# A change to a kernel

A Trainium2 kernel in raw Bass. Each change is traced through the code before it is run; then its result is given, and at the end why.

## The inputs

The reference program's inputs, by name, type and shape:

~~~text
L0_attn_x: float32 [4, 1024, 256]
L0_attn_w_attn: float32 [256, 768]
L0_attn_w_proj: float32 [256, 256]
L0_ffn_wqkv: float32 [2, 256, 1536]
L0_ffn_q_scale: float32 [2, 64]
L0_ffn_k_scale: float32 [2, 64]
L0_ffn_wo: float32 [2, 512, 256]
L0_ffn_ln_g: float32 [2, 256]
L0_ffn_ln_b: float32 [2, 256]
L0_ffn_w1: float32 [2, 256, 1364]
L0_ffn_b1: float32 [2, 1364]
L0_ffn_w2: float32 [2, 682, 256]
L0_ffn_b2: float32 [2, 256]
L1_attn_Wq: float32 [256, 256]
L1_attn_bq: float32 [256]
L1_attn_Wk: float32 [256, 256]
L1_attn_bk: float32 [256]
L1_attn_Wv: float32 [256, 256]
L1_attn_bv: float32 [256]
L1_attn_Wu: float32 [256, 256]
L1_attn_bu: float32 [256]
L1_attn_Wo: float32 [256, 256]
L1_attn_bo: float32 [256]
L1_attn_ln_w: float32 [256]
L1_attn_ln_b: float32 [256]
L1_ffn_W1: float32 [1024, 256]
L1_ffn_b1: float32 [1024]
L1_ffn_W2: float32 [256, 1024]
L1_ffn_b2: float32 [256]
~~~

## The kernel

This version passes the check below. Parts that the changes do not touch are left out, as marked.

~~~python
from contextlib import ExitStack
import numpy as np
import concourse.bass as bass
from concourse import mybir
F32 = mybir.dt.float32
F32R = mybir.dt.float32r
BF16 = mybir.dt.bfloat16
ALU = mybir.AluOpType
ACT = mybir.ActivationFunctionType
AX = mybir.AxisListType
P = 128
B, N, D = 4, 1024, 256
TB = N // P
NT = B * TB
KD = D // P
DEPTH = 2
NRUN = 2 * DEPTH
HEADS, DH = 8, 64
# ... lines 19 to 23 left out
TAILG = 64
U = 4
NIT = NT // U
GRP = NIT
SCALE = 8.0
BIG = 3.0e38
W1_MAIN = (CH - 1) * P
W1_PIECES = ((W1_MAIN, HID, W1_MAIN), (0, 0, W1_MAIN), (2 * W1_MAIN, W1_MAIN, HTAIL), (2 * W1_MAIN + TAILG, HID + W1_MAIN, HTAIL))
KW = 192
H0, D0 = 16, 16
VA = D0 + 1
# ... lines 35 to 37 left out
RING = 4
LAST0 = (CH - 1) * GRP * NRUN
OFF = 16
PAIRS = [(0, 4), (1, 5), (2, 6), (3, 7)]
NG = len(PAIRS)
def shape_constants():
    f = np.float32
    half = np.arange(0, DH, 2, dtype=f)
# ... lines 46 to 58 left out
    HP = P // 2
    lo = q < HP
# ... lines 61 to 68 left out
    bd = np.zeros((P, 4, VA), f)
# ... lines 70 to 74 left out
MI, MC, MB, MD, MK = 0, P, 2 * P, 2 * P + 4 * VA, 3 * P + 4 * VA
MISC = MK + NT
def build(nc, a, out):
    ctx = ExitStack()
    with ctx:
        scope = [ctx]
        def sb(name, shape, dt=F32):
            return scope[-1].enter_context(nc.sbuf_tensor(name, shape, dt))
        def sem(name):
            return ctx.enter_context(nc.semaphore(name))
# ... lines 85 to 88 left out
        bank = [ctx.enter_context(nc.psum_tensor(f"bank{i}", [P, 512], F32)) for i in range(8)]
        X = sb("X", [P, NT, D])
        Y = sb("Y", [P, NT, D])
        scope.append(ExitStack())
        raw = sb("raw", [P, 3072])
        raw2 = sb("raw2", [P, KD * FF])
# ... lines 95 to 99 left out
        identf = misc[:, MI:MI + P]
# ... lines 101 to 105 left out
        mhalf = sb("mhalf", [P, 16])
        eps = sb("eps", [P, TB])
# ... lines 108 to 110 left out
        vec = sb("vec", [P, 32])
# ... lines 112 to 116 left out
        st, mv, rv = stats[0], meanvar[0], rstd[0]
# ... lines 118 to 120 left out
        Vleft = [[sb(f"V{n}{i}", [P, INNER]) for n in ("lo", "hi")] for i in range(2)]
        s_raw, s_raw2, s_small = sem("raw"), sem("raw2"), sem("small")
        s_prepA, s_prepB, s_prepV, s_prepP = sem("prepA"), sem("prepB"), sem("prepV"), sem("prepP")
# ... lines 124 to 136 left out
        nm = [sb(f"nmax{i}", [P, HEADS]) for i in range(2)]
# ... lines 138 to 190 left out
        wg_h, wg_l = sb("wgate_hi", [P, 5 * KD * D], F32R), sb("wgate_lo", [P, 5 * KD * D], F32R)
        wgate2 = sb("wgate_o", [P, KD * D])
        sb("kept_bias_rows", [P, 2 * D])
        wgate1 = sb("wgate", [P, 4 * KD * D])
        rows = rot[:, :, :, :].rearrange("p a t d -> p (a t d)")
        def gate_weight(x, i, n=1):
            return x[:, KD * D * i:KD * D * (i + n)].rearrange("p (k n) -> p k n", k=KD)
        wkv, wqg, wug, wog = (gate_weight(x, i, n) for x, i, n in ((wgate1, 0, 2), (wgate1, 2, 1), (wgate1, 3, 1), (wgate2, 0, 1)))
# ... lines 199 to 219 stand in the diff
        s_stb = sem("s_stb")
        s_vs = [sem(f"s_vs{i}") for i in range(U)]
        s_x = [sem(f"s_x{i}") for i in range(2)]
        s_passed = ctx.enter_context(nc.semaphore("s_passed"))
        s_peHT, s_acHT, s_dvHT, s_peV, s_acV, s_plRN = sem("s_peHT"), sem("s_acHT"), sem("s_dvHT"), sem("s_peV"), sem("s_acV"), sem("s_plRN")
        s_peQK, s_acSQ, s_dvRT, s_dvSS, s_plAD, s_peKT, s_acKT = ([sem(f"{x}{j}") for j in "qk"] for x in ("s_peQK", "s_acSQ", "s_dvRT", "s_dvSS", "s_plAD", "s_peKT", "s_acKT"))
        s_dvQN = sem("s_dvQN")
        s_peS, s_dvMX, s_acEX, s_plPN, s_pePT, s_acPT = ([sem(f"{x}{g}") for g in range(NG)] for x in ("s_peS", "s_dvMX", "s_acEX", "s_plPN", "s_pePT", "s_acPT"))
        s_pePV, s_dvRS = ([sem(f"{x}{h}") for h in range(2)] for x in ("s_pePV", "s_dvRS"))
# ... lines 229 to 231 left out
        s_dvHL, s_peW2, s_dvYB, s_peHF, s_sHB, s_mdvY = sem("s_dvHL"), sem("s_peW2"), sem("s_dvYB"), sem("s_peHF"), sem("s_sHB"), sem("s_mdvY")
        s_lndvST, s_lndvAG, s_lnplRV, s_lndvXN, s_lnsST = sem("s_lndvST"), sem("s_lndvAG"), sem("s_lnplRV"), sem("s_lndvXN"), sem("s_lnsST")
        z_dvST, z_dvAG, z_plRV, z_dvXN, z_peTR, z_acHT = sem("z_dvST"), sem("z_dvAG"), sem("z_plRV"), sem("z_dvXN"), sem("z_peTR"), sem("z_acHT")
        z_dvHT, z_peQK, z_peV, z_acRL, z_acEX, z_dvQK = sem("z_dvHT"), sem("z_peQK"), sem("z_peV"), sem("z_acRL"), sem("z_acEX"), sem("z_dvQK")
        z_acV, z_peTQ, z_acTQ, z_peAT, z_dvAT, z_peNU = sem("z_acV"), sem("z_peTQ"), sem("z_acTQ"), sem("z_peAT"), sem("z_dvAT"), sem("z_peNU")
        z_peDL, z_acSC, z_acCY, z_dvDN, z_dvRC, z_dvY = sem("z_peDL"), sem("z_acSC"), sem("z_acCY"), sem("z_dvDN"), sem("z_dvRC"), sem("z_dvY")
        z_peTY, z_acTY, z_dvTY, z_pePR, z_dvX, z_plMG = sem("z_peTY"), sem("z_acTY"), sem("z_dvTY"), sem("z_pePR"), sem("z_dvX"), sem("z_plMG")
        z_dvYS, z_dvYA, z_plYR, z_dvYN = sem("z_dvYS"), sem("z_dvYA"), sem("z_plYR"), sem("z_dvYN")
        z_peTK, z_acTK, z_peYB = sem("z_peTK"), sem("z_acTK"), sem("z_peYB")
# ... lines 241 to 247 stand in the diff
                      s_peHT, s_acHT, s_dvHT, s_peV, s_acV, s_plRN, *s_peQK, *s_acSQ, *s_dvRT, *s_dvSS, *s_plAD, s_dvQN, *s_peKT,
                      *s_acKT, *s_peS, *s_dvMX, *s_acEX, *s_plPN, *s_pePT, *s_acPT, *s_pePV, *s_dvRS,
                      s_acOT, s_dvOT, s_peWO, s_dvY, s_plM0, s_dvST, s_dvAG, s_plRV, s_dvXN, s_peTR, s_acHI, s_dvLO,
                      s_dvGH, s_peG, s_peA, s_acU, s_dvHD, s_xxHH, s_acHH, s_dvHL, s_peW2, s_dvYB, s_peHF, s_sHB, s_mdvY,
                      z_dvST, z_dvAG, z_plRV, z_dvXN, z_peTR, z_acHT,
# ... lines 253 to 259 stand in the diff
            need = {}
            cnt = {}
            def inside(T):
                return not isinstance(T, int) or 0 <= T < NT
            def loop(n, body):
                with e.Fori(0, n) as i:
                    body(i)
            def three(o, lh, ll, rh, rl, start, stop):
                e.matmul(o, lh, rh, start=start, stop=False)
                e.matmul(o, lh, rl, start=False, stop=False)
                return e.matmul(o, ll, rh, start=False, stop=stop)
# ... lines 271 to 321 left out
                def half(u, j):
                    return qk[u % 2][:, j * INNER:(j + 1) * INNER]
# ... lines 324 to 489 left out
                def tr(n):
                    G = G0 + n
                    e.wait_ge(s_dvXN, U * G + U + OFF)
                    e.wait_ge(s_dvLO, 2 * G + OFF)
                    for k in range(KD):
                        for u in range(U):
                            i = e.transpose(bank[k][:, u * P:(u + 1) * P], Xn[:, u, k * P:(k + 1) * P], identf)
                        i.then_inc(s_peTR, 1)
# ... lines 498 to 702 left out
                def pr(T, u):
                    e.wait_ge(z_dvTY, T + 1 + OFF)
                    proj(bank[3][:, 0:D], yTh, yTl, wp_h, wp_l, 0, D).then_inc(z_pePR, 1)
# ... lines 706 to 740 left out
            def loads_gate():
# ... lines 742 to 744 left out
                for dst, name in ((bkv[:, 0:D], 'bk'), (bkv[:, D:2 * D], 'bv'), (burow, 'bu'), (lnw, 'ln_w'), (lnb, 'ln_b'), (borow, 'bo')):
                    prep['raw2'] += 16
                prep['small'] += 16
            def gated_attention():
                e.wait_ge(s_raw, prep['raw'] + OFF)
                e.wait_ge(s_raw2, prep['raw2'] + OFF)
                e.wait_ge(s_small, prep['small'] + OFF)
# ... lines 752 to 855 stand in the diff
            for c in range(2):
                for l in range(DEPTH):
                    run = DEPTH * c + l
                    more = l + 1 < DEPTH
                    following = (lambda: loads_A(l + 1)) if more else loads_lin if c == 0 else loads_F
                    if run == 0:
                        e.wait_ge(s_small, prep['small'] + OFF)
# ... lines 863 to 875 left out
        def scalar_program(e):
# ... lines 877 to 881 left out
            def loop(n, body):
                with e.Fori(0, n) as i:
                    body(i)
# ... lines 885 to 918 left out
                def half(u, j):
                    return qk[u % 2][:, j * INNER:(j + 1) * INNER]
# ... lines 921 to 1043 left out
            def ffn(pas, cb, l0, final=False, next_loads=None, more=False):
# ... lines 1045 to 1047 left out
                def tr(n, par):
                    G = G0 + n
                    behind = ternary and isinstance(n, int) and n == GRP
                    e.wait_ge(s_peG, cb + nch * (n - 1) + OFF)
                    for k in range(KD):
                        e.wait_ge(s_peTR, 2 * G + k + 1 + OFF)
                        if l0 and not behind:
                            e.activation(gF[k][:, :], bank[k][:, :], ACT.Identity, bias=vec[:, 4 + k:5 + k], scale=vec[:, k:k + 1]).then_inc(s_acHI, 1)
                        else:
                            e.activation(gTh[par][:, k, :], bank[k][:, :], ACT.Copy).then_inc(s_acHI, 1)
# ... lines 1058 to 1091 left out
                def group(n, par):
                    first = isinstance(n, int) and n == 0
                    final_ = isinstance(n, int) and n == GRP - 1
                    for c in range(nch):
# ... lines 1096 to 1098 left out
                        if ternary and first and c == 2:
                            e.wait_ge(s_raw, cnt['raw'] + OFF)
                            size(raw[:, 0:CF * D], 0)
                        if ternary and first and c == 4:
                            e.wait_ge(s_raw2, cnt['raw2'] + OFF)
                            e.wait_ge(s_prepA, cnt['A'] + 1 + OFF)
                            size(raw2[:, 0:KD * FF], 1)
                        if joined and first and c == 3:
# ... lines 1107 to 1112 stand in the diff
                    e.wait_ge(s_small, prep['small'] + OFF)
                if not joined:
                    tr(0, 0)
                if l0:
                    prep_w2(pas)
# ... lines 1118 to 1195 left out
            def loads_gate():
                prep['raw'] += 32
                for dst, name in ((wqg, 'L1_attn_Wq'), (wug, 'L1_attn_Wu'), (wog, 'L1_attn_Wo')):
                    prep['raw'] += 16
                for dst, name in ((bkv[:, 0:D], 'bk'), (bkv[:, D:2 * D], 'bv'), (burow, 'bu'), (lnw, 'ln_w'), (lnb, 'ln_b'), (borow, 'bo')):
# ... lines 1201 to 1255 stand in the diff
                for l in range(DEPTH):
                    run = DEPTH * c + l
                    more = l + 1 < DEPTH
                    following = (lambda: loads_A(l + 1)) if more else loads_lin if c == 0 else loads_F
# ... lines 1260 to 1271 left out
        def vector_program(e):
# ... lines 1273 to 1277 left out
            def loop(n, body):
                with e.Fori(0, n) as i:
                    body(i)
            def flat(ap):
                return ap.rearrange('p a c -> p (a c)')
            def tile(buf, T):
                return flat(buf[:, bass.ds(T, 1), :])
# ... lines 1285 to 1359 left out
                def half(u, j):
                    return qk[u % 2][:, j * INNER:(j + 1) * INNER]
# ... lines 1362 to 1533 left out
            def ffn(pas, cb, l0, final=False, next_loads=None, more=False, follow=None):
# ... lines 1535 to 1544 left out
                def tr(n, par):
                    G = G0 + n
                    for k in range(KD):
                        hi, lo = gTh[par][:, k, :], gTl[par][:, k, :]
                        e.wait_ge(s_acHI, 2 * G + k + 1 + OFF)
                        full = bank[k]
                        if l0:
                            full = gF[k]
                            e.tensor_copy(hi, full[:, :]).then_inc(s_dvGH, 1)
                            e.wait_ge(s_dvGH, 2 * G + k + 1 + OFF)
                        e.tensor_tensor(lo, full[:, :], hi.bitcast(F32), ALU.subtract).then_inc(s_dvLO, 1)
# ... lines 1556 to 1622 left out
                def gated_group(n, par):
                    first = isinstance(n, int) and n == 0
                    more = not (isinstance(n, int) and n == GRP - 1)
# ... lines 1626 to 1646 left out
                def relu_group(n, par, pending=None):
                    first = isinstance(n, int) and n == 0
# ... lines 1649 to 1654 stand in the diff
                            ffn_stats(pas, l0, n + 1, 0, 2)
                        if c == 1 and more:
                            ffn_stats(pas, l0, n + 1, 2, U)
                        if c == 3 and more:
                            norm_rows(n + 1)
                        if c == 5 and more:
# ... lines 1661 to 1743 left out
                def y_(T, u):
                    e.wait_ge(z_dvRC, T + 1 + OFF)
                    e.tensor_tensor(y0[:, :].rearrange('p (h d) -> p h d', h=H0), heads32()[:, :, 0:D0], rc[:, :].unsqueeze(2).to_broadcast([P, H0, D0]), ALU.mult).then_inc(z_dvY, 1)
# ... lines 1747 to 1749 left out
                def pr(T, u):
                    e.wait_ge(z_pePR, T + 1 + OFF)
                    e.tensor_tensor(tile(X, T), bank[3][:, 0:D], tile(X, T), ALU.add).then_inc(z_dvX, 1)
# ... lines 1753 to 1813 left out
            def loads_gate():
                prep['raw'] += 32
                for dst, name in ((wqg, 'L1_attn_Wq'), (wug, 'L1_attn_Wu'), (wog, 'L1_attn_Wo')):
                    prep['raw'] += 16
                for dst, name in ((bkv[:, 0:D], 'bk'), (bkv[:, D:2 * D], 'bv'), (burow, 'bu'), (lnw, 'ln_w'), (lnb, 'ln_b'), (borow, 'bo')):
# ... lines 1819 to 1943 stand in the diff
            for c in range(2):
                for l in range(DEPTH):
                    run = DEPTH * c + l
                    more = l + 1 < DEPTH
                    following = (lambda: loads_A(l + 1)) if more else loads_lin if c == 0 else loads_F
# ... lines 1949 to 1969 left out
        def gpsimd_program(e):
# ... lines 1971 to 1975 left out
            def loop(n, body):
                with e.Fori(0, n) as i:
                    body(i)
            def flat(ap):
                return ap.rearrange('p a c -> p (a c)')
            def tile(buf, T):
                return flat(buf[:, bass.ds(T, 1), :])
# ... lines 1983 to 2041 left out
                def half(u, j):
                    return qk[u % 2][:, j * INNER:(j + 1) * INNER]
# ... lines 2044 to 2189 left out
            def linear_attention():
# ... lines 2191 to 2207 left out
                def rv_(T, u):
                    r = u % 2
                    e.wait_ge(z_dvAG, T + 1 + OFF)
                    e.tensor_tensor(rv0[:, r:r + 1], mv0[:, r, 1:2], eps[:, 0:1], ALU.add).then_inc(z_plRV, 1)
                    e.wait_ge(z_plRV, 2 * T + 1 + OFF)
                    e.tensor_tensor(rv0[:, r:r + 1], rv0[:, r:r + 1], mhalf[:, 0:1], ALU.pow).then_inc(z_plRV, 1)
# ... lines 2214 to 2219 left out
                def slot(T, u):
                    if inside(T + 2):
                        rv_(T + 2, (u + 2) % TB)
                    if inside(T + 3):
                        mg(T + 3, (u + 3) % TB)
                    if inside(T - 2):
                        yr_(T - 2, (u - 2) % TB)
                    if isinstance(T, int) and 2 <= T < 8:
                        if T == 2:
                            e.wait_ge(s_small, prep['small'] + OFF)
                        rotary(T - 2)
# ... lines 2231 to 2242 left out
            def loads_gate():
# ... lines 2244 to 2246 left out
                for dst, name in ((bkv[:, 0:D], 'bk'), (bkv[:, D:2 * D], 'bv'), (burow, 'bu'), (lnw, 'ln_w'), (lnb, 'ln_b'), (borow, 'bo')):
                    prep['raw2'] += 16
                prep['small'] += 16
            def gated_attention():
                e.wait_ge(s_raw, prep['raw'] + OFF)
                e.wait_ge(s_raw2, prep['raw2'] + OFF)
# ... lines 2253 to 2290 stand in the diff
                for l in range(DEPTH):
                    run = DEPTH * c + l
                    more = l + 1 < DEPTH
                    following = (lambda: loads_A(l + 1)) if more else loads_lin if c == 0 else loads_F
# ... lines 2295 to 2311 left out
        def sync_program(e):
# ... lines 2313 to 2316 left out
            def loop(n, body):
                with e.Fori(0, n) as i:
                    body(i)
            def flat(ap):
                return ap.rearrange('p a c -> p (a c)')
            def tile(buf, T):
                return flat(buf[:, bass.ds(T, 1), :])
# ... lines 2324 to 2385 left out
                def slot(T, u):
                    if inside(T + 4):
                        ld(run, T + 4, (u + 4) % U)
                    if inside(T - 1):
                        vs_(T - 1, (u - 1) % U)
                    if inside(T - 3):
                        wo_(run, T - 3, (u - 3) % U)
# ... lines 2393 to 2511 left out
                def slot(T, u):
                    if inside(T - 3):
                        y_norm(T - 3, (u - 3) % U)
# ... lines 2515 to 2612 left out
~~~

## The check

Each version is built for the chip and then run in the instruction-level simulator with its race detector on. The run must end, and the outputs must be finite and agree with the reference within bounds. A version can fail by a data race, a semaphore race, a deadlock, NaN or inf, wrong values, a read of memory that it has not written, or a refusal by the build. The simulator fills memory that was never written with NaN and refuses most reads of bytes that still belong to an earlier tile.

## Change 1, to the kernel above

~~~diff
--- before.py
+++ after.py
@@ -199,21 +199,20 @@
         wkv2, wqg2, wug2, wog2 = ((gate_weight(wg_h, i, n), gate_weight(wg_l, i, n)) for i, n in ((0, 2), (2, 1), (3, 1), (4, 1)))
         bkv = rows[:, 0:2 * D]
         burow, lnw, lnb, borow = (rows[:, D * i:D * (i + 1)] for i in (2, 3, 4, 5))
-        Xn1 = [sb(f"lny{i}", [P, D]) for i in range(2)]
-        st1, mv1, rv1 = sb("st1", [P, TB, 6]), sb("mv1", [P, TB, 2]), sb("rv1", [P, TB])
-        st2, mv2, rv2 = sb("st2", [P, TB, 6]), sb("mv2", [P, TB, 2]), sb("rv2", [P, TB])
-        h1h, h1l = sb("h1T_hi", [P, KD, TB * P], F32R), sb("h1T_lo", [P, KD, TB * P], F32R)
+        h1h, h1l = sb("h1T_hi", [P, KD, 2 * U * P], F32R), sb("h1T_lo", [P, KD, 2 * U * P], F32R)
         kvb = [sb(f"kv{i}", [P, 2 * D]) for i in range(2)]
         kb = [sb(f"krelu{i}", [P, D]) for i in range(2)]
-        ab, sg, ng = sb("kv_abs", [P, D]), sb("kv_sign", [P, D]), sb("kv_neg", [P, D])
-        kvm = sb("kvm", [P, D])
-        q1 = Y[:, TB:2 * TB, :].rearrange("p t c -> p (t c)").rearrange("p (k x) -> p k x", k=KD)
-        oA = Y[:, 0:TB, :]
-        us = [sb(f"u{i}", [P, D]) for i in range(2)]
+        y1 = [sb(f"y1_{i}", [P, D]) for i in range(2)]
+        Xn1 = [sb(f"lny{i}", [P, D]) for i in range(2)]
+        st1, mv1, rv1, nm1 = sb("st1", [P, 2 * U, 6]), sb("mv1", [P, 2 * U, 2]), sb("rv1", [P, 2 * U]), sb("nm1", [P, 2 * U])
+        st2, mv2, rv2, nm2 = sb("st2", [P, 2, 6]), sb("mv2", [P, 2, 2]), sb("rv2", [P, 2]), sb("nm2", [P, 2])
+        kvm = [sb(f"kvm{i}", [P, D]) for i in range(2)]
+        up, dn1, pos, neg = sb("kv_up", [P, D]), sb("kv_down", [P, D]), sb("kv_pos", [P, D]), sb("kv_neg", [P, D])
         o1 = [sb(f"o1_{i}", [P, D]) for i in range(2)]
-        y1 = [sb(f"y1_{i}", [P, D]) for i in range(2)]
         y1h = [sb(f"y1T_hi{i}", [P, D], F32R) for i in range(2)]
         y1l = [sb(f"y1T_lo{i}", [P, D], F32R) for i in range(2)]
+        us = Y[:, 0:2 * TB, :]
+        q1 = Y[:, 2 * TB:4 * TB, :].rearrange("p t c -> p (t c)").rearrange("p (k x) -> p k x", k=KD)
         scope.pop().close()
         s_ld = [sem(f"s_ld{i}") for i in range(U)]
         s_st = [sem(f"s_st{i}") for i in range(U)]
@@ -241,7 +240,7 @@
         s_acHH = sem("s_acHH")
         g_peKV, g_dvKV, g_acK, g_peKK, g_dvC, g_peQ = sem("g_peKV"), sem("g_dvKV"), sem("g_acK"), sem("g_peKK"), sem("g_dvC"), sem("g_peQ")
         g_acQ, g_peO, g_dvS2, g_dvA2, g_acO, g_plR2 = sem("g_acQ"), sem("g_peO"), sem("g_dvS2"), sem("g_dvA2"), sem("g_acO"), sem("g_plR2")
-        g_peU, g_dvO, g_plO, g_dvU = sem("g_peU"), sem("g_dvO"), sem("g_plO"), sem("g_dvU")
+        g_peU, g_acXN, g_plO, g_dvU = sem("g_peU"), sem("g_acXN"), sem("g_plO"), sem("g_dvU")
         g_plBO = sem("g_plBO")
         everything = [s_prepV, *s_x, s_raw, s_lndvST, s_lndvAG, s_lnplRV, s_lndvXN, s_lnsST, s_prepA, s_prepB, s_small, s_raw2,
                       *s_ld, s_prepP, s_stb, *s_vs, *s_st,
@@ -253,7 +252,7 @@
                       z_dvHT, z_peQK, z_peV, z_acRL, z_acEX, z_dvQK, z_acV, z_peTQ, z_acTQ, z_peAT, z_dvAT, z_peNU,
                       z_peDL, z_acSC, z_acCY, z_dvDN, z_dvRC, z_dvY, z_peTY, z_acTY, z_dvTY, z_pePR, z_dvX, z_plMG,
                       z_dvYS, z_dvYA, z_plYR, z_dvYN, z_peTK, z_acTK, z_peYB, g_peKV, g_dvKV,
-                      g_acK, g_peKK, g_dvC, g_peQ, g_acQ, g_peO, g_dvS2, g_dvA2, g_acO, g_plR2, g_peU, g_dvO, g_plO,
+                      g_acK, g_peKK, g_dvC, g_peQ, g_acQ, g_peO, g_dvS2, g_dvA2, g_acO, g_plR2, g_peU, g_acXN, g_plO,
                       g_dvU, g_plBO]
         def tensor_program(e):
             prep = {'raw': 0, 'raw2': 0, 'small': 0, 'A': 0, 'B': 0, 'V': 0, 'P': 0}
@@ -752,104 +751,93 @@
                 prep['A'] += 1
                 prep['V'] += 1
                 e.wait_ge(s_prepV, prep['V'] + OFF)
-                NCL = 8
-                def tr(b, t):
-                    T = TB * b + t
-                    e.wait_ge(z_dvXN, NT + T + 1 + OFF)
+                LAG1 = TB + 2
+                NCL = 6
+                def ring(T):
+                    return slice(T % (2 * U) * P, T % (2 * U) * P + P)
+                def is_tile(T):
+                    return 0 <= T < NT
+                SLOTS = range(-2, NT + LAG1 + 4)
+                def tr(T):
+                    e.wait_ge(g_acXN, T + 1 + OFF)
                     e.wait_ge(z_dvHT, NT + T + OFF)
-                    e.wait_ge(z_dvTY, NT + TB * b + OFF)
+                    e.wait_ge(z_dvTY, NT + max(0, T - LAG1 - 3) + OFF)
                     for k in range(KD):
-                        i = e.transpose(bank[0][:, k * P:(k + 1) * P], Xn1[t % 2][:, k * P:(k + 1) * P], identf)
+                        i = e.transpose(bank[0][:, k * P:(k + 1) * P], Xn1[T % 2][:, k * P:(k + 1) * P], identf)
                     i.then_inc(z_peTR, 1)
-                def of_tile(o, t, w):
+                def of_tile(o, T, w):
                     for k in range(KD):
-                        x = (slice(None), k, slice(t * P, (t + 1) * P))
+                        x = (slice(None), k, ring(T))
                         i = three(o, h1h[x], h1l[x], w[0][:, k, :], w[1][:, k, :], k == 0, k == KD - 1)
                     return i
-                def kv(b, t):
-                    T = TB * b + t
-                    o = bank[1 + t % 2]
+                def kv(T):
                     e.wait_ge(z_dvHT, NT + T + 1 + OFF)
                     e.wait_ge(g_dvKV, T - 1 + OFF)
-                    e.wait_ge(z_dvX, NT + TB * b + OFF)
-                    of_tile(o[:, :], t, wkv2).then_inc(g_peKV, 1)
-                def kk(b, t):
-                    T = TB * b + t
+                    of_tile(bank[1 + T % 2][:, :], T, wkv2).then_inc(g_peKV, 1)
+                def kk(T):
+                    b, t = T // TB, T % TB
                     e.wait_ge(g_acK, T + 1 + OFF)
                     if t == 0:
                         e.wait_ge(g_dvC, NCL * b + OFF)
                     for x in range(KD):
                         c = slice(x * P, (x + 1) * P)
-                        i = e.matmul(bank[3][:, c], kb[t % 2][:, c], kvb[t % 2][:, D + x * P:D + (x + 1) * P], start=t == 0 and x == 0, stop=t == TB - 1 and x == KD - 1, skip_group_check=True)
+                        i = e.matmul(bank[3][:, c], kb[T % 2][:, c], kvb[T % 2][:, D + x * P:D + (x + 1) * P], start=t == 0 and x == 0, stop=t == TB - 1 and x == KD - 1, skip_group_check=True)
                     i.then_inc(g_peKK, 1)
-                def q(b):
-                    for i in range(4):
-                        c, hf = (i // 2, i % 2)
-                        w = slice(hf * 512, (hf + 1) * 512)
-                        o = bank[4 + i % 2]
-                        e.wait_ge(g_acQ, 4 * b + i - 1 + OFF)
-                        e.wait_ge(g_dvU, TB * b + OFF)
-                        for k in range(KD):
-                            wc = (slice(None), k, slice(c * P, (c + 1) * P))
-                            ins = three(o[:, :], wqg2[0][wc], wqg2[1][wc], h1h[:, k, w], h1l[:, k, w], k == 0, k == KD - 1)
-                        ins.then_inc(g_peQ, 1)
-                def out_(b, t):
-                    T = TB * b + t
-                    o = bank[6 + t % 2][:, 0:D]
-                    e.wait_ge(g_acQ, 4 * b + 4 + OFF)
-                    e.wait_ge(g_dvC, NCL * b + NCL + OFF)
+                def q(g, c):
+                    w = slice(g % 2 * U * P, (g % 2 + 1) * U * P)
+                    e.wait_ge(z_dvHT, NT + U * (g + 1) + OFF)
+                    e.wait_ge(g_acQ, 2 * g + c + OFF)
+                    for k in range(KD):
+                        wc = (slice(None), k, slice(c * P, (c + 1) * P))
+                        i = three(bank[4][:, :], wqg2[0][wc], wqg2[1][wc], h1h[:, k, w], h1l[:, k, w], k == 0, k == KD - 1)
+                    i.then_inc(g_peQ, 1)
+                def u_(T):
+                    e.wait_ge(g_dvU, T + OFF)
+                    e.wait_ge(z_dvX, NT + max(0, T - LAG1 - 3) + OFF)
+                    of_tile(bank[5][:, 0:D], T, wug2).then_inc(g_peU, 1)
+                def out_(T):
+                    x0 = T % (2 * TB) * P
+                    e.wait_ge(g_acQ, 2 * (T // U) + 2 + OFF)
+                    e.wait_ge(g_dvC, NCL * (T // TB) + NCL + OFF)
                     e.wait_ge(g_acO, T - 1 + OFF)
                     for x in range(KD):
-                        i = e.matmul(o[:, x * P:(x + 1) * P], q1[:, x, t * P:(t + 1) * P], kvm[:, x * P:(x + 1) * P], start=True, stop=True)
+                        c = slice(x * P, (x + 1) * P)
+                        i = e.matmul(bank[6 + T % 2][:, c], q1[:, x, x0:x0 + P], kvm[T // TB % 2][:, c], start=True, stop=True)
                     i.then_inc(g_peO, 1)
-                def u_(b, t):
-                    T = TB * b + t
-                    r = t % 2
-                    o = bank[4 + r][:, 0:D]
-                    e.wait_ge(g_dvU, T - 1 + OFF)
-                    e.wait_ge(g_acQ, 4 * b + 4 + OFF)
-                    of_tile(o, t, wug2).then_inc(g_peU, 1)
-                def y_(b, t):
-                    T = TB * b + t
-                    r = t % 2
+                def y_(T):
                     e.wait_ge(z_dvY, NT + T + 1 + OFF)
-                    e.wait_ge(z_dvHT, NT + TB * b + TB + OFF)
                     e.wait_ge(z_dvTY, NT + T + OFF)
+                    e.wait_ge(z_dvHT, NT + min(NT, T + LAG1 + 4) + OFF)
                     for k in range(KD):
-                        i = e.transpose(bank[0][:, k * P:(k + 1) * P], y1[r][:, k * P:(k + 1) * P], identf)
+                        i = e.transpose(bank[0][:, k * P:(k + 1) * P], y1[T % 2][:, k * P:(k + 1) * P], identf)
                     i.then_inc(z_peTY, 1)
-                def pr(b, t):
-                    T = TB * b + t
-                    r = t % 2
-                    o = bank[1 + r][:, 0:D]
+                def pr(T):
                     e.wait_ge(z_dvTY, NT + T + 1 + OFF)
-                    e.wait_ge(g_dvKV, TB * b + TB + OFF)
-                    e.wait_ge(z_dvX, NT + T - 1 + OFF)
+                    e.wait_ge(z_dvX, NT + T + OFF)
+                    e.wait_ge(g_dvU, min(NT, T + LAG1 + 4) + OFF)
                     for k in range(KD):
                         lt = slice(k * P, (k + 1) * P)
-                        i = three(o, y1h[r][:, lt], y1l[r][:, lt], wog2[0][:, k, :], wog2[1][:, k, :], k == 0, k == KD - 1)
+                        i = three(bank[5][:, 0:D], y1h[T % 2][:, lt], y1l[T % 2][:, lt], wog2[0][:, k, :], wog2[1][:, k, :], k == 0, k == KD - 1)
                     i.then_inc(z_pePR, 1)
-                def batch(b, last):
-                    tr(b, 0)
-                    for t in range(TB):
-                        if t + 1 < TB:
-                            tr(b, t + 1)
-                        kv(b, t)
-                        if t > 0:
-                            kk(b, t - 1)
-                    kk(b, TB - 1)
-                    q(b)
-                    for t in range(TB):
-                        out_(b, t)
-                    for t in range(TB + 3):
-                        if 1 <= t <= TB:
-                            y_(b, t - 1)
-                        if t < TB:
-                            u_(b, t)
-                        if 2 <= t < TB + 2:
-                            pr(b, t - 2)
-                loop(B - 1, lambda b: batch(b, False))
-                batch(B - 1, True)
+                def slot(T):
+                    if is_tile(T + 1):
+                        tr(T + 1)
+                    if is_tile(T - LAG1):
+                        out_(T - LAG1)
+                    if is_tile(T):
+                        kv(T)
+                    if is_tile(T - LAG1 - 2):
+                        y_(T - LAG1 - 2)
+                    if is_tile(T):
+                        u_(T)
+                    if is_tile(T - 1):
+                        kk(T - 1)
+                    if T % 2 == 0 and 4 <= T < NT + 4:
+                        q(T // U - 1, T % U // 2)
+                    if is_tile(T - LAG1 - 3):
+                        pr(T - LAG1 - 3)
+                for T in SLOTS:
+                    slot(T)
                 e.wait_ge(z_dvX, NT + NT + OFF)
             loads_A(0)
             first_rest = ffn(NRUN, CH * GRP * NRUN, False)
@@ -1107,6 +1095,15 @@
                             turned(CF - 1, bank[3])
                         if c == TRAT and (ternary or not final_):
                             tr(n + 1, 1 - par)
+                        if joined and final_ and c == 1:
+                            e.wait_ge(s_raw, prep['raw'] + OFF)
+                            e.wait_ge(s_raw2, prep['raw2'] + OFF)
+                            e.wait_ge(s_small, prep['small'] + OFF)
+                            e.activation(wg_h[:, 0:2 * KD * D], wgate1[:, 0:2 * KD * D], ACT.Copy)
+                        if joined and final_ and c == 2:
+                            e.activation(wg_h[:, 2 * KD * D:4 * KD * D], wgate1[:, 2 * KD * D:], ACT.Copy)
+                        if joined and final_ and c == 3:
+                            e.activation(wg_h[:, 4 * KD * D:], wgate2[:, :], ACT.Copy).then_inc(s_prepA, 1)
                 if joined:
                     e.wait_ge(s_small, cnt['small'] + OFF)
                 elif l0:
@@ -1201,55 +1198,58 @@
                     prep['raw2'] += 16
                 prep['small'] += 16
             def gated_attention():
-                e.wait_ge(s_raw, prep['raw'] + OFF)
-                e.wait_ge(s_raw2, prep['raw2'] + OFF)
-                e.wait_ge(s_small, prep['small'] + OFF)
-                e.activation(wg_h[:, 0:4 * KD * D], wgate1[:, :], ACT.Copy)
-                e.activation(wg_h[:, 4 * KD * D:], wgate2[:, :], ACT.Copy).then_inc(s_prepA, 1)
                 prep['A'] += 1
                 prep['V'] += 1
-                def tr(b, t):
-                    T = TB * b + t
+                LAG1 = TB + 2
+                NCL = 6
+                def ring(T):
+                    return slice(T % (2 * U) * P, T % (2 * U) * P + P)
+                def is_tile(T):
+                    return 0 <= T < NT
+                SLOTS = range(-2, NT + LAG1 + 4)
+                def xn(T):
+                    x = T % (2 * U)
+                    e.wait_ge(z_plRV, 2 * NT + 4 * (T // U) + 4 + OFF)
+                    e.wait_ge(z_peTR, NT + T - 1 + OFF)
+                    e.activation(Xn1[T % 2][:, :], X[:, T, :], ACT.Identity, bias=nm1[:, x:x + 1], scale=rv1[:, x:x + 1]).then_inc(g_acXN, 1)
+                def hi(T):
                     e.wait_ge(z_peTR, NT + T + 1 + OFF)
-                    e.activation(h1h[:, :, t * P:(t + 1) * P], bank[0][:, 0:D].rearrange('p (k x) -> p k x', k=KD), ACT.Copy).then_inc(z_acHT, 1)
-                def kv(b, t):
-                    T = TB * b + t
+                    e.wait_ge(g_peQ, 2 * (T // U - 1) + OFF)
+                    e.activation(h1h[:, :, ring(T)], bank[0][:, 0:D].rearrange('p (k x) -> p k x', k=KD), ACT.Copy).then_inc(z_acHT, 1)
+                def k_(T):
                     e.wait_ge(g_dvKV, T + 1 + OFF)
                     e.wait_ge(g_peKK, T - 1 + OFF)
-                    e.activation(kb[t % 2][:, :], kvb[t % 2][:, 0:D], ACT.Relu).then_inc(g_acK, 1)
-                def q(b):
-                    for i in range(4):
-                        c, hf = (i // 2, i % 2)
-                        w = slice(hf * 512, (hf + 1) * 512)
-                        o = bank[4 + i % 2]
-                        e.wait_ge(g_peQ, 4 * b + i + 1 + OFF)
-                        e.activation(q1[:, c, w], o[:, :], ACT.Relu, bias=vec[:, c:c + 1]).then_inc(g_acQ, 1)
-                def out_(b, t):
-                    T = TB * b + t
-                    o = bank[6 + t % 2][:, 0:D]
-                    e.wait_ge(g_dvS2, T + 1 + OFF)
-                    e.wait_ge(g_dvO, TB * b + OFF)
-                    e.activation(oA[:, t, :], o, ACT.Copy).then_inc(g_acO, 1)
-                def y_(b, t):
-                    T = TB * b + t
-                    r = t % 2
+                    e.activation(kb[T % 2][:, :], kvb[T % 2][:, 0:D], ACT.Relu).then_inc(g_acK, 1)
+                def q(g, c):
+                    x0 = U * g % (2 * TB) * P
+                    e.wait_ge(g_peQ, 2 * g + c + 1 + OFF)
+                    if g >= U:
+                        e.wait_ge(g_peO, U * (g - 3) + OFF)
+                    e.activation(q1[:, c, x0:x0 + U * P], bank[4][:, :], ACT.Relu, bias=vec[:, c:c + 1]).then_inc(g_acQ, 1)
+                def o_(T):
+                    x = T % 2
+                    e.wait_ge(g_plR2, 4 * T + 4 + OFF)
+                    e.wait_ge(z_dvY, NT + T - 1 + OFF)
+                    e.activation(o1[x][:, :], bank[6 + T % 2][:, 0:D], ACT.Identity, bias=nm2[:, x:x + 1], scale=rv2[:, x:x + 1]).then_inc(g_acO, 1)
+                def y_(T):
                     e.wait_ge(z_peTY, NT + T + 1 + OFF)
                     e.wait_ge(z_pePR, NT + T - 1 + OFF)
-                    e.activation(y1h[r][:, :], bank[0][:, 0:D], ACT.Copy).then_inc(z_acTY, 1)
-                def batch(b, last):
-                    tr(b, 0)
-                    for t in range(TB):
-                        if t + 1 < TB:
-                            tr(b, t + 1)
-                        kv(b, t)
-                    q(b)
-                    for t in range(TB):
-                        out_(b, t)
-                    for t in range(TB + 3):
-                        if 1 <= t <= TB:
-                            y_(b, t - 1)
-                loop(B - 1, lambda b: batch(b, False))
-                batch(B - 1, True)
+                    e.activation(y1h[T % 2][:, :], bank[0][:, 0:D], ACT.Copy).then_inc(z_acTY, 1)
+                def slot(T):
+                    if is_tile(T + 1):
+                        hi(T + 1)
+                    if is_tile(T + 2):
+                        xn(T + 2)
+                    if T % 2 == 1 and 5 <= T < NT + 4:
+                        q(T // U - 1, T % U // 2)
+                    if is_tile(T):
+                        k_(T)
+                    if is_tile(T - LAG1 - 2):
+                        y_(T - LAG1 - 2)
+                    if is_tile(T - LAG1):
+                        o_(T - LAG1)
+                for T in SLOTS:
+                    slot(T)
                 e.wait_ge(z_dvX, NT + NT + OFF)
             loads_A(0)
             for c in range(2):
@@ -1649,6 +1649,12 @@
                     more = not (isinstance(n, int) and n == GRP - 1)
                     for c in range(CF):
                         relu_piece(n, c)
+                        if pas == NRUN and not more and 3 <= c < 5:
+                            e.wait_ge(s_prepA, prep['A'] + 1 + OFF)
+                            x = slice((c - 3) * 2 * KD * D, (c - 2) * 2 * KD * D)
+                            e.tensor_tensor(wg_l[:, x], wgate1[:, x], wg_h[:, x].bitcast(F32), ALU.subtract)
+                        if pas == NRUN and not more and c == 5:
+                            e.tensor_tensor(wg_l[:, 4 * KD * D:], wgate2[:, :], wg_h[:, 4 * KD * D:].bitcast(F32), ALU.subtract).then_inc(s_prepV, 1)
                         if pending and c == 0:
                             pending()
                         if c == 0 and more:
@@ -1819,125 +1825,93 @@
                     prep['raw2'] += 16
                 prep['small'] += 16
             def gated_attention():
-                e.wait_ge(s_raw, prep['raw'] + OFF)
-                e.wait_ge(s_raw2, prep['raw2'] + OFF)
-                e.wait_ge(s_small, prep['small'] + OFF)
                 prep['A'] += 1
-                e.wait_ge(s_prepA, prep['A'] + OFF)
-                e.tensor_tensor(wg_l[:, 0:4 * KD * D], wgate1[:, :], wg_h[:, 0:4 * KD * D].bitcast(F32), ALU.subtract)
-                e.tensor_tensor(wg_l[:, 4 * KD * D:], wgate2[:, :], wg_h[:, 4 * KD * D:].bitcast(F32), ALU.subtract).then_inc(s_prepV, 1)
                 prep['V'] += 1
                 bd = misc[:, MD:MD + P]
-                NCL = 8
-                def ln1(b):
-                    for t in range(TB):
-                        i = e.bn_stats(st1[:, t, :], tile(X, TB * b + t))
+                LAG1 = TB + 2
+                NCL = 6
+                def ring(T):
+                    return slice(T % (2 * U) * P, T % (2 * U) * P + P)
+                def is_tile(T):
+                    return 0 <= T < NT
+                SLOTS = range(-2, NT + LAG1 + 4)
+                def stats1(g):
+                    if g >= 2:
+                        e.wait_ge(z_plRV, 2 * NT + 4 * (g - 1) + OFF)
+                    for T in range(U * g, U * (g + 1)):
+                        i = e.bn_stats(st1[:, T % (2 * U), :], X[:, T, :])
                     i.then_inc(z_dvST, 1)
-                    e.wait_ge(z_dvST, NT + b + 1 + OFF)
-                    e.sem_inc(s_passed, 1)
-                    for t in range(TB):
-                        i = e.bn_aggr(mv1[:, t, :], st1[:, t, :])
+                    e.wait_ge(z_dvST, NT + g + 1 + OFF)
+                    for T in range(U * g, U * (g + 1)):
+                        i = e.bn_aggr(mv1[:, T % (2 * U), :], st1[:, T % (2 * U), :])
                     i.then_inc(z_dvAG, 1)
-                def ln2(b, t):
-                    T = TB * b + t
-                    e.wait_ge(z_plRV, 2 * NT + 2 * b + 2 + OFF)
-                    e.wait_ge(z_peTR, NT + T - 1 + OFF)
-                    e.tensor_scalar(Xn1[t % 2][:, :], tile(X, T), mv1[:, t, 0:1], rv1[:, t:t + 1], ALU.subtract, ALU.mult).then_inc(z_dvXN, 1)
-                def tr(b, t):
-                    T = TB * b + t
+                def lo(T):
                     e.wait_ge(z_acHT, NT + T + 1 + OFF)
-                    e.tensor_tensor(h1l[:, :, t * P:(t + 1) * P], bank[0][:, 0:D].rearrange('p (k x) -> p k x', k=KD), h1h[:, :, t * P:(t + 1) * P].bitcast(F32), ALU.subtract).then_inc(z_dvHT, 1)
-                def kv(b, t):
-                    T = TB * b + t
-                    o = bank[1 + t % 2]
+                    e.tensor_tensor(h1l[:, :, ring(T)], bank[0][:, 0:D].rearrange('p (k x) -> p k x', k=KD), h1h[:, :, ring(T)].bitcast(F32), ALU.subtract).then_inc(z_dvHT, 1)
+                def kv(T):
                     e.wait_ge(g_peKV, T + 1 + OFF)
                     e.wait_ge(g_peKK, T - 1 + OFF)
-                    e.tensor_tensor(kvb[t % 2][:, :], o[:, :], bkv, ALU.add).then_inc(g_dvKV, 1)
+                    e.tensor_tensor(kvb[T % 2][:, :], bank[1 + T % 2][:, :], bkv, ALU.add).then_inc(g_dvKV, 1)
+                def u_(T):
+                    e.wait_ge(g_peU, T + 1 + OFF)
+                    e.tensor_tensor(us[:, T % (2 * TB), :], bank[5][:, 0:D], burow, ALU.add).then_inc(g_dvU, 1)
                 def clamp(b):
-                    n = [NCL * b]
                     kv_ = bank[3][:, 0:D]
-                    def do(i):
-                        i.then_inc(g_dvC, 1)
-                        n[0] = n[0] + 1
-                        e.wait_ge(g_dvC, n[0] + OFF)
+                    m = kvm[b % 2]
                     e.wait_ge(g_peKK, TB * b + TB + OFF)
-                    e.wait_ge(g_peO, TB * b + OFF)
-                    do(e.tensor_scalar(ng[:, :], kv_, -1.0, None, ALU.mult))
-                    do(e.tensor_tensor(ab[:, :], kv_, ng[:, :], ALU.max))
-                    do(e.tensor_scalar(ab[:, :], ab[:, :], 0.01, 100.0, ALU.max, ALU.min))
-                    do(e.tensor_scalar(sg[:, :], kv_, 0.0, None, ALU.is_gt))
-                    do(e.tensor_scalar(ng[:, :], kv_, 0.0, None, ALU.is_lt))
-                    do(e.tensor_tensor(sg[:, :], sg[:, :], ng[:, :], ALU.subtract))
-                    do(e.tensor_tensor(ab[:, :], ab[:, :], sg[:, :], ALU.mult))
-                    do(e.tensor_tensor(kvm[:, :].rearrange('p (a c) -> p a c', a=KD), ab[:, :].rearrange('p (a c) -> p a c', a=KD), bd.unsqueeze(1).to_broadcast([P, KD, P]), ALU.mult))
-                def out_(b, t):
-                    T = TB * b + t
-                    o = bank[6 + t % 2][:, 0:D]
+                    e.wait_ge(g_peO, TB * (b - 1) + OFF)
+                    e.tensor_scalar(up[:, :], kv_, 0.01, 100.0, ALU.max, ALU.min).then_inc(g_dvC, 1)
+                    e.tensor_scalar(dn1[:, :], kv_, -0.01, -100.0, ALU.min, ALU.max).then_inc(g_dvC, 1)
+                    e.wait_ge(g_dvC, NCL * b + 1 + OFF)
+                    e.scalar_tensor_tensor(pos[:, :], kv_, 0.0, up[:, :], ALU.is_gt, ALU.mult).then_inc(g_dvC, 1)
+                    e.wait_ge(g_dvC, NCL * b + 2 + OFF)
+                    e.scalar_tensor_tensor(neg[:, :], kv_, 0.0, dn1[:, :], ALU.is_lt, ALU.mult).then_inc(g_dvC, 1)
+                    e.wait_ge(g_dvC, NCL * b + 4 + OFF)
+                    e.tensor_tensor(pos[:, :], pos[:, :], neg[:, :], ALU.add).then_inc(g_dvC, 1)
+                    e.wait_ge(g_dvC, NCL * b + 5 + OFF)
+                    e.tensor_tensor(m[:, :].rearrange('p (a c) -> p a c', a=KD), pos[:, :].rearrange('p (a c) -> p a c', a=KD), bd.unsqueeze(1).to_broadcast([P, KD, P]), ALU.mult).then_inc(g_dvC, 1)
+                def stats2(T):
+                    x = T % 2
                     e.wait_ge(g_peO, T + 1 + OFF)
-                    e.bn_stats(st2[:, t, :], o).then_inc(g_dvS2, 1)
-                def ln3(b):
-                    e.wait_ge(g_dvS2, TB * b + TB + OFF)
-                    e.sem_inc(s_passed, 1)
-                    for t in range(TB):
-                        i = e.bn_aggr(mv2[:, t, :], st2[:, t, :])
-                    i.then_inc(g_dvA2, 1)
-                def u_(b, t):
-                    T = TB * b + t
-                    r = t % 2
-                    o = bank[4 + r][:, 0:D]
-                    e.wait_ge(g_plR2, 2 * b + 2 + OFF)
-                    e.wait_ge(g_acO, TB * b + t + 1 + OFF)
-                    e.wait_ge(z_dvY, NT + T - 1 + OFF)
-                    e.tensor_scalar(o1[r][:, :], oA[:, t, :], mv2[:, t, 0:1], rv2[:, t:t + 1], ALU.subtract, ALU.mult).then_inc(g_dvO, 1)
-                    e.wait_ge(g_peU, T + 1 + OFF)
-                    e.tensor_tensor(us[r][:, :], o, burow, ALU.add).then_inc(g_dvU, 1)
-                def y_(b, t):
-                    T = TB * b + t
-                    r = t % 2
+                    e.bn_stats(st2[:, x, :], bank[6 + T % 2][:, 0:D]).then_inc(g_dvS2, 1)
+                    e.wait_ge(g_dvS2, T + 1 + OFF)
+                    e.wait_ge(g_plR2, 4 * (T - 1) + OFF)
+                    e.bn_aggr(mv2[:, x, :], st2[:, x, :]).then_inc(g_dvA2, 1)
+                def y_(T):
                     e.wait_ge(g_plO, 2 * T + 2 + OFF)
                     e.wait_ge(g_dvU, T + 1 + OFF)
                     e.wait_ge(z_peTY, NT + T - 1 + OFF)
-                    e.tensor_tensor(y1[r][:, :], us[r][:, :], o1[r][:, :], ALU.mult).then_inc(z_dvY, 1)
-                def y_low(b, t):
-                    T = TB * b + t
-                    r = t % 2
+                    e.tensor_tensor(y1[T % 2][:, :], us[:, T % (2 * TB), :], o1[T % 2][:, :], ALU.mult).then_inc(z_dvY, 1)
+                def y_low(T):
                     e.wait_ge(z_acTY, NT + T + 1 + OFF)
-                    e.tensor_tensor(y1l[r][:, :], bank[0][:, 0:D], y1h[r][:, :].bitcast(F32), ALU.subtract).then_inc(z_dvTY, 1)
-                def pr(b, t):
-                    T = TB * b + t
-                    r = t % 2
-                    o = bank[1 + r][:, 0:D]
+                    e.tensor_tensor(y1l[T % 2][:, :], bank[0][:, 0:D], y1h[T % 2][:, :].bitcast(F32), ALU.subtract).then_inc(z_dvTY, 1)
+                def pr(T):
                     e.wait_ge(z_pePR, NT + T + 1 + OFF)
-                    e.wait_ge(g_plBO, b + 1 + OFF)
-                    e.tensor_tensor(tile(X, T), o, tile(X, T), ALU.add).then_inc(z_dvX, 1)
-                def batch(b, last):
-                    ln2(b, 0)
-                    ln2(b, 1)
-                    tr(b, 0)
-                    for t in range(TB):
-                        if t + 2 < TB:
-                            ln2(b, t + 2)
-                        if t + 1 < TB:
-                            tr(b, t + 1)
-                        kv(b, t)
-                    clamp(b)
-                    if not last:
-                        ln1(b + 1)
-                    for t in range(TB):
-                        out_(b, t)
-                    ln3(b)
-                    for t in range(TB + 3):
-                        if 1 <= t <= TB:
-                            y_(b, t - 1)
-                        if t >= 3:
-                            pr(b, t - 3)
-                        if t < TB:
-                            u_(b, t)
-                        if 1 <= t <= TB:
-                            y_low(b, t - 1)
-                ln1(0)
-                loop(B - 1, lambda b: batch(b, False))
-                batch(B - 1, True)
+                    e.wait_ge(g_plBO, T + 1 + OFF)
+                    e.tensor_tensor(X[:, T, :], bank[5][:, 0:D], X[:, T, :], ALU.add).then_inc(z_dvX, 1)
+                def slot(T):
+                    if T == -2:
+                        stats1(0)
+                    if is_tile(T + 1):
+                        lo(T + 1)
+                    if is_tile(T - LAG1 - 4):
+                        pr(T - LAG1 - 4)
+                    if is_tile(T - LAG1):
+                        stats2(T - LAG1)
+                    if is_tile(T - LAG1 - 1):
+                        y_(T - LAG1 - 1)
+                    if is_tile(T):
+                        kv(T)
+                    if is_tile(T - LAG1 - 2):
+                        y_low(T - LAG1 - 2)
+                    if is_tile(T):
+                        u_(T)
+                    if T % U == 0 and is_tile(T + U):
+                        stats1(T // U + 1)
+                    if T % TB == 0 and T >= TB and T <= NT:
+                        clamp(T // TB - 1)
+                for T in SLOTS:
+                    slot(T)
                 e.wait_ge(z_dvX, NT + NT + OFF)
             loads_A(0)
             first_norm = ffn(NRUN, CH * GRP * NRUN, False)
@@ -2253,38 +2227,53 @@
                 e.wait_ge(s_small, prep['small'] + OFF)
                 prep['A'] += 1
                 prep['V'] += 1
-                def ln1(b):
-                    e.wait_ge(z_dvAG, NT + b + 1 + OFF)
-                    e.tensor_tensor(rv1[:, :], mv1[:, :, 1], eps[:, 0:TB], ALU.add).then_inc(z_plRV, 1)
-                    e.wait_ge(z_plRV, 2 * NT + 2 * b + 1 + OFF)
-                    e.tensor_tensor(rv1[:, :], rv1[:, :], mhalf[:, 0:TB], ALU.pow).then_inc(z_plRV, 1)
-                def bo(b):
-                    e.wait_ge(z_dvXN, NT + TB * b + TB + OFF)
-                    v = X[:, bass.ds(TB * b, TB), :]
-                    e.tensor_tensor(v, v, borow.unsqueeze(1).to_broadcast([P, TB, D]), ALU.add).then_inc(g_plBO, 1)
-                def ln3(b):
-                    e.wait_ge(g_dvA2, b + 1 + OFF)
-                    e.tensor_tensor(rv2[:, :], mv2[:, :, 1], eps[:, 0:TB], ALU.add).then_inc(g_plR2, 1)
-                    e.wait_ge(g_plR2, 2 * b + 1 + OFF)
-                    e.tensor_tensor(rv2[:, :], rv2[:, :], mhalf[:, 0:TB], ALU.pow).then_inc(g_plR2, 1)
-                def u_(b, t):
-                    T = TB * b + t
-                    r = t % 2
-                    e.wait_ge(g_dvO, T + 1 + OFF)
+                LAG1 = TB + 2
+                NCL = 6
+                def ring(T):
+                    return slice(T % (2 * U) * P, T % (2 * U) * P + P)
+                def is_tile(T):
+                    return 0 <= T < NT
+                SLOTS = range(-2, NT + LAG1 + 4)
+                def deviation(rv, nm, mv, n, done, before):
+                    e.tensor_tensor(rv, mv[:, :, 1], eps[:, 0:n], ALU.add).then_inc(done, 1)
+                    e.tensor_scalar(nm, mv[:, :, 0], -1.0, None, ALU.mult).then_inc(done, 1)
+                    e.wait_ge(done, before + 2 + OFF)
+                    e.tensor_tensor(rv, rv, mhalf[:, 0:n], ALU.pow).then_inc(done, 1)
+                    e.wait_ge(done, before + 3 + OFF)
+                    e.tensor_tensor(nm, nm, rv, ALU.mult).then_inc(done, 1)
+                def rv_(g):
+                    x = slice(g % 2 * U, g % 2 * U + U)
+                    e.wait_ge(z_dvAG, NT + g + 1 + OFF)
+                    if g >= 2:
+                        e.wait_ge(g_acXN, U * (g - 1) + OFF)
+                    deviation(rv1[:, x], nm1[:, x], mv1[:, x, :], U, z_plRV, 2 * NT + 4 * g)
+                def r2_(T):
+                    x = slice(T % 2, T % 2 + 1)
+                    e.wait_ge(g_dvA2, T + 1 + OFF)
+                    e.wait_ge(g_acO, T - 1 + OFF)
+                    deviation(rv2[:, x], nm2[:, x], mv2[:, x, :], 1, g_plR2, 4 * T)
+                def bo(T):
+                    e.wait_ge(g_acXN, T + 1 + OFF)
+                    e.tensor_tensor(X[:, T, :], X[:, T, :], borow, ALU.add).then_inc(g_plBO, 1)
+                def o_(T):
+                    r = T % 2
+                    e.wait_ge(g_acO, T + 1 + OFF)
                     e.tensor_tensor(o1[r][:, :], o1[r][:, :], lnw, ALU.mult).then_inc(g_plO, 1)
                     e.wait_ge(g_plO, 2 * T + 1 + OFF)
                     e.tensor_tensor(o1[r][:, :], o1[r][:, :], lnb, ALU.add).then_inc(g_plO, 1)
-                def batch(b, last):
-                    bo(b)
-                    if not last:
-                        ln1(b + 1)
-                    ln3(b)
-                    for t in range(TB + 3):
-                        if t < TB:
-                            u_(b, t)
-                ln1(0)
-                loop(B - 1, lambda b: batch(b, False))
-                batch(B - 1, True)
+                def slot(T):
+                    if T == -2:
+                        rv_(0)
+                    if is_tile(T - LAG1):
+                        r2_(T - LAG1)
+                    if is_tile(T):
+                        bo(T)
+                    if T % U == 0 and is_tile(T + U):
+                        rv_(T // U + 1)
+                    if is_tile(T - LAG1):
+                        o_(T - LAG1)
+                for T in SLOTS:
+                    slot(T)
                 e.wait_ge(z_dvX, NT + NT + OFF)
             loads_A(0)
             for c in range(2):
~~~

### Trace

1. Diff in order.
- Allocation: `h1h/h1l` become 2·U·P wide, `us` and `q1` move into `Y`, `oA` and the old `ab/sg/ng` go. `nm1`, `nm2`, a second `kvm` and `up/dn1/pos/neg` arrive.
- Semaphores: `g_dvO` gives way to `g_acXN`.
- TensorE: batch loops become one static slot schedule; banks 1, 2, 4 and 5 are redistributed.
- ScalarE: the `wg_h` cast moves into the ffn's final group; `xn` and `o_` are new.
- VectorE: the `wg_l` subtraction moves into `relu_group`; `stats1` goes per group of four and `stats2` per tile, and the clamp has six steps.
- GpSimd: `deviation`, `bo` and `o_` go per tile.

2. Space. `h1h` keeps 2·1024 columns. `kvm` adds 1024 bytes and the clamp scratch another 1024. `us` gives back 2048, and `st2/mv2/rv2` shrink from 288 bytes to about 56. `nm1` and `nm2` add about 40. Growth is nil, so no new space problem arises.

3. `Y` views. `us = Y[:, 0:16, :]` and `q1 = Y[:, 16:32, :]` are disjoint. `q1` is [P, 2, 2048]; the largest `x0` is 15·128 = 1920, ending at 2048. `us` tile T overwrites T-16, read by `y_(T-16)` at vector slot T-5; in TensorE's slot T `y_(T-12)` waits `z_dvY` NT+T-11 before `u_(T)`, and VectorE's `u_(T)` waits `g_peU` T+1, so that read is known complete. `q(g, c)` for g >= 4 waits `g_peO` for 4(g-3), exactly the last tile of group g-4. Both reuses are covered.

4. Moved weight cast. ScalarE waits raw, raw2 and small at c == 1, casts three pieces and increments `s_prepA` on the last. VectorE waits `prep['A'] + 1` at c == 3, subtracts three pieces and increments `s_prepV` on the last. The slices 0:2, 2:4 and 4:5 of KD·D cover everything. VectorE's dropped waits for `bkv` and `burow` are inherited through `s_prepA`. Whether `prep` already includes `loads_gate` there, and what formerly lay under `wg_h` and `wg_l`, stands in lines left out. This remains an open risk, not a finding.

5. Does TensorE now start too early, since `s_prepV` fires inside the ffn? `tr(0)` waits `g_acXN` 1. That needs `xn(0)`, which needs `z_plRV` 2·NT+4, then `z_dvAG` NT+1 from `stats1(0)`, issued after VectorE's ffn. ScalarE's ffn precedes `xn(0)` on its own queue. The handover still holds.

6. Statistics ring. `stats1(g)` is issued at T = 4(g-1): T = 0, 4, ..., 24 gives g = 1 to 7, and g = 0 comes at T = -2. It waits `z_plRV` 2·NT+4(g-1), so group g-2 has been consumed. `rv_(g)` waits `g_acXN` 4(g-1), the last reader of that half. In `deviation`, the waits before+2 and before+3 separate the GpSimd read-after-writes, which the Trainium skill's GPSIMD reference wants when a different core wrote the partitions. Operands are [P, 4] or [P, 1] in SBUF and legal.

7. `X[:, T, :]`: `stats1`, then `xn`, then `bo` (waits `g_acXN` T+1), then `pr` (waits `g_plBO` T+1). This chain is total. `Xn1` reuse: `xn(T)` waits `z_peTR` NT+T-1, so `tr(T-2)` is done.

8. `h1h` ring. `hi(8)` at scalar slot 7 waits `g_peQ` 2. `q(0,0)` is at PE slot 4 and `q(0,1)` at slot 6; the latter needs `g_acQ` 1 from scalar slot 5. No cycle. `kv(0..3)` and `u_(0..3)` come before slot 6 in TensorE order, and matmuls complete in order, so `g_peQ` covers them. `h1l` follows through `z_acHT`. The last q, slot 34, is g = 7, c = 1; the scalar one is at 35.

9. Bank 0. At slot s, `tr(s+1)` waits `z_dvTY` NT+(s-12), which is `y_low(s-13)` from vector slot s-1. Then `y_(s-12)` waits `z_dvHT` NT+s+2, which is `lo(s+1)` at the start of vector slot s. For s = 20: tr(21) needs count 8 and y_(8) needs 22. ACT and DVE reads are chained by `z_acHT` and `z_acTY`.

10. Bank 5. `u_(s)` waits `z_dvX` NT+(s-13), `pr(s-14)`, which vector runs near the start of slot s from the PE product of slot s-1. `pr(s-13)` waits `g_dvU` s+1. At s = 44, `pr(31)` waits min(32, 45) = 32; vector `pr(31)` runs at slot 45, the last of range(-2, 46). `NT + NT` is reached.

11. Banks 1 and 2: `kv(T)` waits `g_dvKV` T-1. Bank 4: q waits `g_acQ` 2g+c, every earlier evacuation. Banks 6 and 7: `out_(T)` waits `g_acO` T-1, and `o_` follows `stats2` through `g_dvA2` and `g_plR2`. No two engines meet in a bank.

12. Bank 3 and clamp. Clamp(0) at slot 8 waits `g_peKK` 8, from `kk(7)` at PE slot 8; `kk(8)` at slot 9 waits `g_dvC` 6. Exactly six increments exist. `kvm[b%2]` reuse waits `g_peO` 8(b-1), the end of batch b-2; for b = 2 that is 8 tiles, issued by slot 17, and the clamp is at slot 24. Values: positive entries give clip(kv, 0.01, 100), negative ones its mirror, zero gives zero, as before. Each `scalar_tensor_tensor` has one PSUM tensor input, as the skill's PSUM page requires. The start flag at t == 0, x == 0 clears bank 3's bits, so the second half overwrites.

13. `o1` and `y1`. `o_(T)` waits `z_dvY` NT+T-1, so `y_(T-2)` has read `o1`. GpSimd waits `g_acO` T+1, and vector waits `g_plO` 2T+2. `stats2` waits `g_plR2` 4(T-1); `r2_` waits `g_acO` T-1. Bias -mean·rstd with scale rstd equals the old normalisation. For vector slot s, `y_(s-11)` needs scalar `o_` at slot s-1, which needs PE and vector work of slot s-1 only. No cycle.

14. Removed `sem_inc(s_passed)`: no printed wait reads `s_passed`. `z_dvXN` has no remaining printed gated wait, and its readers were moved to `g_acXN`.

15. Weighing. No printed line yields a race, cycle or wrong value. The riskiest new access is the early write of `wg_h`/`wg_l` during the ffn's last group. For its inputs it is closed by `e.wait_ge(s_raw, prep['raw'] + OFF)` and the two waits after it. Its destination's earlier users cannot be seen. The forecast is a pass, with leftover risk of a data race there.

Verdict before the run: it passes the check (chance of passing: 75 in 100).

### Result

The version passed the check. It also gave the right result on a Trainium2 chip.

## Why change 1 passed

A near version failed with a data race:

~~~text
PsumBankConflict: PSUM bank conflict (core 0): DVE READ(bank5) and the earlier PE WRITE(bank5) both use PSUM bank 5, partitions 0-31, and nothing orders them: the earlier instruction is PE instruction #22991 and engine DVE is only synchronized with PE instructions through #22977.
Prior Instruction I-14172 :  PE Matmult out=[dt.float32@bank5_set+256:[[512, 128], [1, 256]]] in=[dt.float32r@wgate_hi_set+1792:[[2560, 128], [1, 256]], dt.float32r@h1T_lo_set+1152:[[2048, 128], [1, 128]]] start_tensor_calc=False stop_tensor_calc=True tile_size=(128, 128) tile_position=(0, 0)  update:S[g_peU]++1
[cut]
~~~

From that version to this one (the hunks that bear on the fault; 10 others are left out):

~~~diff
--- before.py
+++ after.py
@@ -794,6 +793,7 @@
                     i.then_inc(g_peQ, 1)
                 def u_(T):
-                    e.wait_ge(g_dvU, T - 1 + OFF)
-                    of_tile(half(bank[5], T), T, wug2).then_inc(g_peU, 1)
+                    e.wait_ge(g_dvU, T + OFF)
+                    e.wait_ge(z_dvX, NT + max(0, T - LAG1 - 3) + OFF)
+                    of_tile(bank[5][:, 0:D], T, wug2).then_inc(g_peU, 1)
                 def out_(T):
                     x0 = T % (2 * TB) * P
@@ -1857,7 +1855,7 @@
                 def u_(T):
                     e.wait_ge(g_peU, T + 1 + OFF)
-                    e.tensor_tensor(us[:, T % (2 * TB), :], half(bank[5], T), burow, ALU.add).then_inc(g_dvU, 1)
+                    e.tensor_tensor(us[:, T % (2 * TB), :], bank[5][:, 0:D], burow, ALU.add).then_inc(g_dvU, 1)
                 def clamp(b):
-                    kv_ = half(bank[3], b)
+                    kv_ = bank[3][:, 0:D]
                     m = kvm[b % 2]
                     e.wait_ge(g_peKK, TB * b + TB + OFF)
~~~

The near version broke at bank 5. PE writes every `u_` product there and VectorE reads it back. The passing `u_(T)` waits `e.wait_ge(g_dvU, T + OFF)`, so tile T-1 has been evacuated before PE writes tile T.

The near version waited only `T - 1` and alternated `half(bank[5], T)`. That protects the bytes but not the bank: PE could write one half while VectorE read the other.

The message's PE write fits. It updates `g_peU`, and `bank5_set+256` is the odd half. `wgate_hi_set+1792` is 3·512 + 256, the second k block of `wug2`. `h1T_lo_set+1152` is 1024 + 128, ring slot 1.

The DVE read is likely `u_` of the preceding tile. From #22977 to #22991 is 14, the two transposes, six `kv` matmuls and six `u_` matmuls of slot 1, if only those are counted. That points to T = 1, likely.

The rule comes from the message and from the Trainium skill's PSUM page: guard by bank and quadrant, not by address. The page measures disjoint columns of one bank colliding on trn2.

Now `pr` shares the bank too. `e.wait_ge(z_dvX, NT + max(0, T - LAG1 - 3) + OFF)` in `u_`, with the `z_dvX` and `g_dvU` waits in `pr`, keeps those uses apart.

The trace in hindsight. The forecast was right. Step 10 came nearest. It checked the `z_dvX` wait in `u_` and the `g_dvU` wait in `pr`, but never the wait `e.wait_ge(g_dvU, T + OFF)` in `u_`. For T from 1 to 11 no `pr` has been issued before `u_(T)`, and no `y_` either, so that line alone guards bank 5. Step 11's "No two engines meet in a bank" holds, but bank 5's own evacuation was left unargued.

Step 2 is false in "shrink from 288 bytes to about 56": `st2`, `mv2` and `rv2` now take 48 + 16 + 8 = 72 bytes. The net is still a shrinkage, of 176 bytes.

Step 1 is false in two details. `q1` does not move into `Y`: it was already a view of `Y` and only grows and shifts there. On GpSimd `deviation` goes per tile only in `r2_`; `rv_` runs it per group of four.

Step 13's "PE and vector work of slot s-1 only" leaves out GpSimd: `o_(T)` waits `g_plR2` 4T+4, which comes from `r2_(T)` in the GpSimd slot of the same number. That adds no cycle.

Step 4 rested on left-out lines for the `prep` counts and the earlier users of `wg_h` and `wg_l`. The pass settles that doubt for the checker, and the chip run gave the right result.

To carry over. When a rotation of whole PSUM banks is replaced by a shared bank or by halves of one, check that the writer waits for the other engine's read of the immediately preceding tile, because disjoint columns in the same bank and quadrant still conflict.
